# A change to a kernel

A Trainium2 kernel in raw Bass. Each change is traced through the code before it is run; then its result is given, and at the end why.

## The inputs

From the reference program:

~~~python
kernel_name = 'mk_prb_d2_jaxref_r8_6015a4'
~~~

The reference program's inputs, by name, type and shape:

~~~text
L0_attn_x: float32 [1, 2048, 128]
L0_attn_W: float32 [128]
L0_attn_U: float32 [128]
L0_attn_time_mix_k: float32 [1, 1, 128]
L0_attn_time_mix_v: float32 [1, 1, 128]
L0_attn_time_mix_r: float32 [1, 1, 128]
L0_attn_Wk: float32 [128, 128]
L0_attn_Wv: float32 [128, 128]
L0_attn_Wr: float32 [128, 128]
L0_attn_Wo: float32 [128, 128]
L0_ffn_wr: float32 [128, 8]
L0_ffn_br: float32 [8]
L0_ffn_w1: float32 [8, 128, 512]
L0_ffn_b1: float32 [8, 512]
L0_ffn_w2: float32 [8, 512, 128]
L0_ffn_b2: float32 [8, 128]
L1_attn_w_qkv: float32 [128, 384]
L1_attn_w_out: float32 [128, 128]
L1_ffn_W_r: float32 [128, 128]
L1_ffn_W_k: float32 [128, 128]
L1_ffn_W_v: float32 [128, 128]
L1_ffn_mu_r: float32 [128]
L1_ffn_mu_k: float32 [128]
~~~

## The kernel

This version passes the check below. Parts that the changes do not touch are left out, as marked.

~~~python
import concourse.bass as bass
from concourse import mybir
from contextlib import ExitStack
import math
def two_layer_kernel(nc: bass.Bass, x, vecs, w_t, router_w, router_b, expert_w1, expert_w2, expert_b1, expert_b2, w_qkv, w_out, out):
    fp32, bf16, fp16 = mybir.dt.float32, mybir.dt.bfloat16, mybir.dt.float16
    i32, u32 = mybir.dt.int32, mybir.dt.uint32
    ALU, ACT, AX = mybir.AluOpType, mybir.ActivationFunctionType, mybir.AxisListType
    P = 128
    T, C = x.shape[1], x.shape[2]
    NT = T // P
    CH = 512
    NC = T // CH
    TPC = CH // P
    E = router_w.shape[1]
    F = expert_w1.shape[2]
    NF = F // P
    RING = 3
    MT = NT + E - 1
    YE = 8
    XT = 4
    LEAD = 12
    LAST = MT - 3
    ROUND = 1.5 * 2.0 ** 23
    H, HD = 16, 8
    G, HG = 4, 4
    NKT = T // P
    NQ = T // CH
    assert NQ == NC == G == 4
    SCALE = float(HD) ** -0.5
    UNIT = 2.0 ** 23
    SPLIT = (2.0 ** 12 * SCALE / math.log(2.0), 2.0 ** 11)
    NEG = -1e38
    KV, KM = NKT - 1, NKT - 2
    NV = 6
    TILES = HG * NKT - NV
    W = 3
    PR = 5
    GROUPS = NQ * G
    V_STEPS = ((4, 6, 8, 10, 13, 15), (4, 7, 9, 11, 13, 15), (5, 7, 9, 11, 13, 15))
    V_ORDER = (((KV, 0), (KV, 1), (KV, 3), (KM, 1), (KV, 2), (KM, 0)),
               ((KV, 2), (KV, 0), (KV, 1), (KV, 3), (KM, 1), (KM, 0)),
               ((KV, 1), (KV, 2), (KV, 0), (KM, 1), (KM, 0), (KV, 3)))
    V_ORDER_FIRST = ((KV, 0), (KV, 3), (KV, 2), (KV, 1), (KM, 0), (KM, 1))
    V_STEPS_FIRST = (11, 12, 13, 14, 15, 18)
    NORMS_UNIT, BOUND_UNIT, VALUE_UNITS = 1, 2, (3, 6)
    FLAG_EXP = 16
    EARLY = 4
    KEY_BANK = (0, 3, 3, 5)
    QUERY_BANK = (1, 4, 4, 3)
    NORM_BANK = (6, 6, 6, 7)
    V_VALUES = (6, 8, 7)
    MIX_UNITS = (10, 13)
    MIX_FIRST = (13, 15)
    MIX_TILES = (10, 11, 12, 13)
    EXP_BIAS = 1013283008.0
    EXP_POLY = (-1.57029483e-01, 1.23106585e+01, 2.30538527e+01, 3.76799112e+01)
    EPS = 1e-5
    SAFE = 226.0
    x_t = x.rearrange("a (n p) c -> p (a n) c", p=P)
    out_t = out.rearrange("a (n p) c -> p (a n) c", p=P)
    rows = nc.dram_tensor("rows", (T, C), fp32, kind="Internal").ap()
    rows_t = rows.rearrange("(p n) c -> p n c", n=NT)
    moe = nc.dram_tensor("moe", (T, C), fp32, kind="Internal").ap()
    moe_t = moe.rearrange("(p n) c -> p n c", n=NT)
    NB = 4
    HR = NB * HD
    KONE = 2.0 ** 15
    SHIFT = -0.5 * SCALE * UNIT / math.log(2.0) / (HD * KONE)
    wide_qk = nc.dram_tensor("wide_qk", (2, C, T), fp32, kind="Internal").ap()
    wide_y = nc.dram_tensor("wide_y", (C, T), fp32, kind="Internal").ap()
    ctx = ExitStack()
    with ctx:
        def sb(name, shape, dt=fp32):
            return ctx.enter_context(nc.sbuf_tensor(name, shape, dt))
        def sem(name):
            return ctx.enter_context(nc.semaphore(name))
        psum = ctx.enter_context(nc.psum_tensor("psum", [P, 8, CH], fp32))
# ... lines 79 to 87 left out
        before = sb("before", [P, P])
# ... lines 89 to 112 left out
        VW = NV // 2 * CH
# ... lines 114 to 199 left out
        S = {n: sem(n) for n in names}
# ... lines 201 to 212 left out
        done_out = sem("done_out")
        def tiles_before(k):
            return 0 if k == 0 else HG * NKT + (k - 1) * TILES
        ALL = tiles_before(GROUPS)
        TRIPLES = (ALL + W - 1) // W
        BRANCH = tiles_before((NQ - 1) * G) // W
        assert BRANCH * W == tiles_before((NQ - 1) * G)
        def score_bank(n):
            return 0 if n < EARLY else W * ((n - EARLY + 1) % 2)
        def qk_bank(s, j):
            return bank[KEY_BANK[j] if s else QUERY_BANK[j]]
        def v_tiles(k):
            return V_ORDER[(k - 1) % 3] if k > 1 else V_ORDER_FIRST
        v_at = {tiles_before(k) // W + (V_STEPS[k % 3] if k else V_STEPS_FIRST)[t]: (k + 1, t)
                for k in range(GROUPS - 1) for t in range(NV)}
        def tile_at(m):
            if m < HG * NKT:
                return 0, m // HG, m % HG
            k, i = divmod(m - HG * NKT, TILES)
            kt, h = divmod(i, HG)
            return (k + 1, kt, h) if kt < KM else (k + 1, kt, h + 2)
        def products_at(m):
            k, kt, h = tile_at(m)
            return k * NKT + kt + (1 if k and kt >= V_VALUES[k % 3] else 0)
        def units_in(k):
            return NKT if k == 0 else NKT - 1
        def unit_end(k, u):
            return min(tiles_before(k) + HG * u + HG - 1, tiles_before(k + 1) - 1)
        def y_bank(i):
            return bank[0 if i >= LAST and (i - LAST) % 2 == 0 else 1]
        block = ctx.enter_context(nc.Block())
        @block.sync
        def _(sp):
# ... lines 246 to 260 left out
            def load_w1(i, s):
                e = sp.value_load(te[0:1, bass.ds(i, 1)], min_val=0, max_val=E - 1)
                sp.dma_start(w1[:, s, :], expert_w1[bass.ds(e, 1), :, :].rearrange("a p n -> p (a n)")).then_inc(w1_in[s], 16)
# ... lines 264 to 282 left out
            def stack(s, g, c, done, pieces=(0, 1)):
                for b, k in ((0, 0), (1, s), (2, 1 - s)):
                    if k in pieces:
                        sp.dma_start(stacks[s][b::NB, g, c], piece[HG * HD * g:HG * HD * (g + 1), s, k, c]).then_inc(done, 16)
            def head_shifts(g, c, done):
                n = (c.stop - c.start) // (2 * P)
                sp.dma_start(q_stack[NB - 1::NB, g, c].rearrange("p (n t) -> p n t", t=2 * P),
                             shift_row[:, g, :].unsqueeze(1).to_broadcast([HR, n, 2 * P])).then_inc(done, 16)
            for j in range(NC):
# ... lines 292 to 302 left out
                if j == 2:
                    sp.wait_ge(S["rows_set"], G)
                    for g in range(G):
                        head_shifts(g, slice(0 if g else CH, T), q_in[g] if g else q_rest_in)
            sp.wait_ge(S["piece_ready"], 2 * NC)
            def pack(r, g):
                sp.wait_ge(S["y_ready"], r * G + g + 2)
                for h in range(HG):
                    sp.dma_start(yT[32 * g + HD * h:32 * g + HD * (h + 1), bass.ds(r * CH, CH)],
                                 y_g[32 * h:32 * h + HD, g % 2, :]).then_inc(y_packed[g % 2], 16)
            def store(j):
                sp.wait_ge(S["x1_ready"], NC + j + 1)
                sp.dma_start(out_t[:, TPC * j:TPC * (j + 1), :], xs[:, TPC * j:TPC * (j + 1), :]).then_inc(done_out, 16)
# ... lines 316 to 343 left out
            def last_block():
                pack(NQ - 1, 0)
                pack(NQ - 1, 1)
                store(0)
                store(1)
                pack(NQ - 1, 2)
                store(2)
                for half in range(2):
                    n = TPC * (NC - 1) + half * TPC // 2
                    sp.wait_ge(S["x1_ready"], 2 * NC + half)
                    sp.dma_start(out_t[:, n:n + TPC // 2, :], xs[:, n:n + TPC // 2, :]).then_inc(done_out, 16)
                sp.wait_ge(done_out, 16 * (NC + 1))
# ... lines 356 to 374 left out
            def step(ins):
                n[0] += 1
                ins.then_inc(S["pool_step"], 1)
            def settle():
                pool.wait_ge(S["pool_step"], n[0])
# ... lines 380 to 401 left out
            def rsqrt(j):
                pool.wait_ge(S["ln_var"], j + 1)
                g = slice(TPC * (j % NC), TPC * (j % NC) + TPC)
                pool.tensor_tensor(rstd[:, g], veps[:, g], halves[:, g], ALU.pow).then_inc(S["ln_rstd"], 1)
                pool.wait_ge(S["ln_rstd"], j + 1)
# ... lines 407 to 415 left out
            def heads(matrix, n, first):
                by_head = matrix.rearrange("r (h d) -> r h d", h=n)
                step(pool.affine_select(out=by_head, in_=by_head, compare_op=ALU.not_equal, fill=SHIFT,
                                        base=first, pattern=[[-1, n], [0, HD]], channel_multiplier=1))
# ... lines 420 to 432 left out
            def mix_weight(j, w, v):
                step(pool.tensor_scalar(mix[:, j, 0, :], wts[:, w, :], vec[:, v:v + 1], None, ALU.mult))
                settle()
                pool.tensor_tensor(mix[:, j, 1, :], wts[:, w, :], mix[:, j, 0, :], ALU.subtract).then_inc(S["mix_ready"], 1)
# ... lines 437 to 443 left out
            def take(i):
                pool.indirect_dma_start(xr[i], None, rows, bass.IndirectOffsetOnAxis(ap=take_row[:, i:i + 1], axis=0),
                                        bounds_check=T - 1, oob_is_err=False).then_inc(rows_in[i // 3], 16)
            def put(i):
                pool.wait_ge(S["moe_y_ready"], i + 1)
                pool.indirect_dma_start(moe, bass.IndirectOffsetOnAxis(ap=put_row[:, i:i + 1], axis=0),
                                        ye[:, i % YE, :], None, bounds_check=T - 1, oob_is_err=False).then_inc(moe_out[i % YE // 2], 16)
# ... lines 451 to 468 left out
            def square(j):
                pool.wait_ge(S["relu_ready"], j + 1)
                c = slice(CH * j, CH * (j + 1))
                pool.tensor_tensor(buf_a[:, c], buf_a[:, c], buf_a[:, c], ALU.mult).then_inc(S["kact_ready"], 1)
# ... lines 473 to 475 left out
        def _(act):
# ... lines 477 to 481 left out
            def copy_k(j):
                act.wait_ge(S["k_mm"], j + 1)
                act.activation(kf[:, CH * j:CH * (j + 1)], bank[2 + j % 3], ACT.Copy).then_inc(S["k_ready"], 1)
            def copy_vr(j):
                c = slice(CH * j, CH * (j + 1))
                act.wait_ge(S["v_mm"], j + 1)
                act.activation(vf[:, c], bank[2 + (NC + 2 * j) % 3], ACT.Copy).then_inc(S["v_ready"], 1)
                act.wait_ge(S["r_mm"], j + 1)
                act.activation(ef[:, c], bank[2 + (NC + 2 * j + 1) % 3], ACT.Exp, scale=-1.0).then_inc(S["e_ready"], 1)
            def wkv_relus(j):
                c = slice(CH * j, CH * (j + 1))
                act.wait_ge(S["wkv_args"], j + 1)
                act.activation(arg[:, j, 2, :], dd[:, c], ACT.Relu)
                act.activation(arg[:, j, 3, :], dd[:, c], ACT.Relu, scale=-1.0).then_inc(S["wkv_relus"], 1)
            def wkv_exps(j):
                act.activation(arg[:, j, 0:2, :], arg[:, j, 0:2, :], ACT.Exp)
                act.wait_ge(S["wkv_relus"], j + 1)
                act.activation(arg[:, j, 2:4, :], arg[:, j, 2:4, :], ACT.Exp, scale=-1.0).then_inc(S["wkv_exps"], 1)
# ... lines 500 to 504 left out
            def copy_xT(i):
                act.wait_ge(S["moe_xT_mm"], i + 1)
                act.activation(xrT[:, i % XT, :], bank[0][:, 0:P], ACT.Copy).then_inc(S["moe_xT_ready"], 1)
            def choice(i):
                return act.value_load(te[0:1, i:i + 1], min_val=0, max_val=E - 1)
            def gelu(i):
                s, e = i % RING, expert[i]
                act.wait_ge(S["moe_h_mm"], i + 1)
                for f in range(NF):
                    g = act.activation(hT[:, s, f * P:(f + 1) * P], bank[5 + s][:, f * P:(f + 1) * P], ACT.Gelu,
                                       bias=b1[:, bass.ds(e * NF + f, 1)])
                g.then_inc(S["moe_h_ready"], 1)
                if i + 1 < MT:
                    expert[i + 1] = choice(i + 1)
            def copy_y(i):
                act.wait_ge(S["moe_y_mm"], i + 1)
                if i >= YE and i % 2 == 0:
                    act.wait_ge(moe_out[i % YE // 2], 32 * (i // YE))
                act.activation(ye[:, i % YE, :], y_bank(i)[:, 0:C], ACT.Copy).then_inc(S["moe_y_ready"], 1)
# ... lines 524 to 549 left out
            def copy_turned(j):
                act.wait_ge(S["xT_mm"], NC + j + 1)
                act.activation(xnT[:, 1 + CH * j:1 + CH * (j + 1)], bank[5], ACT.Copy).then_inc(S["xT_ready"], 1)
            def copy_first_v():
                act.wait_ge(S["v2_mm"], 1)
                act.wait_ge(S["v_ones"], 1)
                act.activation(v_aug[:, 0:TPC, :, 0:HD], bank[2].rearrange("p (t h d) -> p t h d", t=TPC, h=H),
                               ACT.Copy).then_inc(S["v_aug_ready"], 1)
            def split(j, s):
                if s and j >= 2:
                    act.wait_ge(S["norm_mm"], 2 * (j - 1))
                act.wait_ge(S["k2_mm" if s else "q_mm"], j + 1)
                act.activation(piece[:, s, 0, CH * j:CH * (j + 1)], qk_bank(s, j), ACT.Copy, scale=SPLIT[s]).then_inc(S["high_ready"], 1)
                act.activation(sq[:, j % 2, s, :], qk_bank(s, j), ACT.Square).then_inc(S["sq_ready"], 1)
            act.activation(probe[:, :], decay[:, :], ACT.Exp).then_inc(S["probed"], 1)
            def gate(j):
                act.wait_ge(S["fr_mm"], j + 1)
                act.activation(buf_b[:, CH * j:CH * (j + 1)], bank[7 - j % 2], ACT.Tanh, scale=0.5).then_inc(S["fe_ready"], 1)
            def wide_attention():
                with act.Fori(0, G) as g:
                    with act.Fori(0, NQ) as r:
                        with act.Fori(0, NKT) as kt:
                            act.wait_ge(S["wide_scores"], g * (NQ * NKT) + r * NKT + kt + 1)
                            act.wait_ge(S["wide_pv"], g * (NQ * NKT) + r * NKT + kt + 1)
                            act.activation(wide_probs, psum[:, 0:HG, :], ACT.Exp, scale=SCALE).then_inc(S["wide_exp"], 1)
            def exps(n):
                act.wait_ge(S["scores_mm"], n + 1)
                if n >= PR:
                    act.wait_ge(S["pv_mm"], products_at(W * (n - PR) + W - 1) + 1)
                b, s, w = score_bank(n), W * (n % PR), min(W, ALL - W * n)
                act.activation(pair_probs[:, s:s + w, :], psum[:, b:b + w, :], ACT.Exp,
                               scale=math.log(2.0) / UNIT).then_inc(S["exps_done"], 1)
# ... lines 582 to 601 left out
            for k in range((NQ - 1) * G):
                for n in range(tiles_before(k) // W if k else FLAG_EXP, tiles_before(k + 1) // W):
                    exps(n)
                    if G < k <= 2 * G and n == tiles_before(k) // W:
                        gate(k - 1 - G)
            with act.If(narrow):
                for n in range(BRANCH, TRIPLES):
                    exps(n)
            with act.Else():
                wide_attention()
        @block.vector
        def _(dve):
            n = [0]
            def step(ins):
                n[0] += 1
                ins.then_inc(S["dve_step"], 1)
            def settle():
                dve.wait_ge(S["dve_step"], n[0])
            def tile_stats(j):
                row_stats(j)
                row_sums(j)
            def row_stats(j):
                for t in range(TPC * j, TPC * j + TPC):
                    step(dve.bn_stats(stats[:, t, :], xs[:, t, :]))
            def row_sums(j):
                settle()
                for t in range(TPC * j, TPC * j + TPC):
                    step(dve.bn_aggr(mv[:, t, :], stats[:, t, :]))
                settle()
                g = slice(TPC * j, TPC * j + TPC)
                dve.tensor_scalar(veps[:, g], mv[:, g, 1], EPS, None, ALU.add).then_inc(S["ln_var"], 1)
            def normalise(j, turn):
                dve.wait_ge(S["ln_rstd"], turn * NC + j + 1)
                for t in range(TPC * j, TPC * j + TPC):
                    last = dve.tensor_scalar(xn[:, t, 0:C], xs[:, t, :], mv[:, t, 0:1], rstd[:, t:t + 1], ALU.subtract, ALU.mult)
                last.then_inc(S["xn_ready"], 1)
# ... lines 638 to 713 left out
            def rows_known():
                known = bank[7][:, 0:MT]
                dve.wait_ge(S["place_mm"], 1)
                dve.tensor_scalar(take_row[:, :], known, -1.0, 0.0, ALU.add, ALU.max).then_inc(S["rows_known"], 1)
                step(dve.tensor_scalar(empty[:, :], known, 0.0, 2.0 * T, ALU.is_equal, ALU.mult))
                settle()
                dve.scalar_tensor_tensor(put_row[:, :], known, -1.0, empty[:, :], ALU.add, ALU.max).then_inc(S["rows_known"], 1)
# ... lines 721 to 760 left out
            def add_moe(j):
                xj = xs[:, TPC * j:TPC * (j + 1), :].rearrange("p n c -> p (n c)")
                dve.wait_ge(moe_in[j], 16)
                settle()
                step(dve.tensor_tensor(xj, xj, buf_b[:, CH * j:CH * (j + 1)], ALU.add))
                settle()
                dve.sem_inc(S["x1_ready"], 1)
            def norm_max(j):
                dve.wait_ge(S["norm_mm"], 2 * j + 2)
                dve.tensor_reduce(nmax[:, j:j + 1], bank[NORM_BANK[j]][0:64, :], AX.X, ALU.max).then_inc(S["norms_read"], 1)
            def norm_best():
                dve.wait_ge(S["norms_read"], NC)
                dve.tensor_reduce(nbest[:, :], nmax[:, :], AX.X, ALU.max).then_inc(S["norms_set"], 1)
            def low_piece(j, s):
                c = slice(CH * j, CH * (j + 1))
                dve.wait_ge(S["high_ready"], 2 * j + 2 - s)
                dve.wait_ge(S["sq_ready"], 2 * j + 2 - s)
                dve.scalar_tensor_tensor(piece[:, s, 1, c], qk_bank(s, j), SPLIT[s], piece[:, s, 0, c],
                                         ALU.mult, ALU.subtract).then_inc(S["piece_ready"], 1)
            def shifts():
                dve.wait_ge(S["shift_mm"], 1)
                step(dve.tensor_copy(shift[:, :], bank[7][:, 0:1]))
                dve.tensor_copy(row_shift[:, :], bank[7][0:HR, 1:1 + G]).then_inc(S["shift_known"], 1)
            def copy_v(j):
                dve.wait_ge(S["v2_mm"], j + 1)
                dve.tensor_copy(v_aug[:, TPC * j:TPC * (j + 1), :, 0:HD],
                                bank[7].rearrange("p (t h d) -> p t h d", t=TPC, h=H)).then_inc(S["v_aug_ready"], 1)
# ... lines 788 to 861 left out
            def relu(j):
                dve.wait_ge(S["fk_mm"], j + 1)
                dve.tensor_scalar(buf_a[:, CH * j:CH * (j + 1)], bank[7 - j % 2], 0.0, None, ALU.max).then_inc(S["relu_ready"], 1)
            def mixing_v(j):
                c = slice(CH * j, CH * (j + 1))
                dve.wait_ge(S["fkv_mm"], j + 1)
                dve.wait_ge(S["fe_ready"], j + 1)
                dve.scalar_tensor_tensor(buf_b[:, c], buf_b[:, c], 1.0, bank[7 - j % 2], ALU.add, ALU.mult).then_inc(S["z_ready"], 1)
# ... lines 870 to 883 left out
            def finish(j):
                xj = xs[:, TPC * j:TPC * (j + 1), :].rearrange("p n c -> p (n c)")
                dve.wait_ge(S["proj_mm"], j + 1)
                dve.tensor_tensor(xj, xj, bank[7 - j % 2], ALU.add).then_inc(S["x1_ready"], 1)
            def v_read(k, t):
                c = t // 3
                dve.wait_ge(S["v_scores"], NV * (k - 1) + t + 1)
                if k > 1:
                    dve.wait_ge(S["v_done"], 2 * (k - 2) + c + 1)
                dve.tensor_scalar(v_bits[c][:, CH * (t % 3):CH * (t % 3 + 1)], bank[6 + k % 2], EXP_BIAS, 0.0,
                                  ALU.add, ALU.max).then_inc(S["v_read"], 1)
            def v_mantissa(k, c):
                dve.wait_ge(S["v_read"], NV * (k - 1) + 3 * (c + 1))
                dve.wait_ge(S["v_done"], 2 * (k - 1) + c)
                step(dve.tensor_scalar(v_mant.bitcast(i32), v_bits[c], 0x7fffff, 0x3f800000, ALU.bitwise_and, ALU.bitwise_or))
            def v_exponent(c):
                settle()
                step(dve.tensor_scalar(v_bits[c], v_bits[c], 0x7f800000, None, ALU.bitwise_and))
            def v_split(k, c):
                v_mantissa(k, c)
                v_exponent(c)
            def v_term(i):
                settle()
                step(dve.scalar_tensor_tensor(v_sum, v_sum if i else v_mant, EXP_POLY[i], v_mant, ALU.add, ALU.mult))
            def v_scale(k, c):
                settle()
                if k > 1:
                    dve.wait_ge(S["pv_mm"], NKT * (k - 1))
                dve.scalar_tensor_tensor(v_exp[k % 2][c], v_sum, EXP_POLY[3], v_bits[c].bitcast(fp32), ALU.add, ALU.mult).then_inc(S["v_done"], 1)
            def mix_step(k):
                r, g = divmod(k, G)
                if r == 0:
                    relu(g)
                if r == 2:
                    mixing_v(g)
                if r == 3:
                    finish(g)
# ... lines 921 to 1004 left out
        def _(pe):
            pe.wait_ge(S["ident_ready"], 1)
            def transposes(j, turn):
                pe.wait_ge(S["xn_ready"], turn * NC + j + 1)
                if turn == 0 and j >= 2:
                    pe.wait_ge(S["xT_ready"], j - 1)
                if turn == 1 and j:
                    pe.wait_ge(S["xT_ready"], NC + j)
                for t in range(TPC):
                    mm = pe.transpose(bank[5 if turn else j % 2][:, P * t:P * (t + 1)], xn[:, TPC * j + t, 0:C], ident[:, :])
                mm.then_inc(S["xT_mm"], 1)
            def router(j):
                pe.wait_ge(S["xT_ready"], j + 1)
                for t in range(TPC * j, TPC * (j + 1)):
                    mm = pe.matmul(bank[5][:, E * t:E * (t + 1)], xnT[:, 1 + P * t:1 + P * (t + 1)], rw[:, :], start=True, stop=True)
                return mm
            def fill(n, b=7):
                for _ in range(n):
                    pe.matmul(bank[b][:, 0:P], ones[:, :], ones[:, :], start=True, stop=True)
# ... lines 1024 to 1036 left out
            def mixed(b, w, j, done):
                pe.matmul(bank[b], mix[:, w, 0, :], xnT[:, 1 + CH * j:1 + CH * (j + 1)], start=True, stop=False)
                pe.matmul(bank[b], mix[:, w, 1, :], xnT[:, CH * j:CH * (j + 1)], start=False, stop=True).then_inc(done, 1)
            def keys(j):
                if j == 3:
                    pe.wait_ge(S["k_ready"], 1)
                mixed(2 + j % 3, 0, j, S["k_mm"])
            def values_in(j):
                if j == 0:
                    pe.wait_ge(S["k_ready"], 2)
                if j == 1:
                    pe.wait_ge(S["k_ready"], 4)
                if j >= 2:
                    pe.wait_ge(S["e_ready"], j - 1)
                mixed(2 + (NC + 2 * j) % 3, 1, j, S["v_mm"])
            def gates_in(j):
                if j == 0:
                    pe.wait_ge(S["k_ready"], 3)
                else:
                    pe.wait_ge(S["v_ready"], j)
                mixed(2 + (NC + 2 * j + 1) % 3, 2, j, S["r_mm"])
# ... lines 1058 to 1082 left out
            def expert_bias(j):
                pe.matmul(bank[2 + j], hotT[:, P * j:P * (j + 1)], b2, start=True, stop=False)
# ... lines 1085 to 1092 left out
            def turn_x(i):
                if i % 3 == 0:
                    pe.wait_ge(rows_in[i // 3], 16 * min(3, MT - i))
                if i:
                    pe.wait_ge(S["moe_xT_ready"], i)
                pe.transpose(bank[0][:, 0:P], xr[i], ident[:, :]).then_inc(S["moe_xT_mm"], 1)
            def up(i):
                s = i % RING
                pe.wait_ge(w1_in[s], 16 * (i // RING + 1))
                pe.wait_ge(S["moe_xT_ready"], i + 1)
                for f in range(NF):
                    mm = pe.matmul(bank[5 + s][:, P * f:P * (f + 1)], w1[:, s, P * f:P * (f + 1)], xrT[:, i % XT, :], start=True, stop=True)
                mm.then_inc(S["moe_h_mm"], 1)
# ... lines 1106 to 1139 left out
            def bound():
                pe.wait_ge(S["norms_set"], 1)
                pe.matmul(bank[7][0:1, 0:H], nbest[:, :], pairsum[:, :], start=True, stop=True).then_inc(S["flag_mm"], 1)
            def norms(j):
                pe.wait_ge(S["sq_ready"], 2 * j + 2)
                if 0 < j < NC - 1:
                    pe.wait_ge(S["norms_read"], j)
                if j == NC - 1:
                    pe.wait_ge(S["v_aug_ready"], 3)
                for s in range(2):
                    pe.matmul(bank[NORM_BANK[j]][32 * s:32 * s + 32, :], headsel[:, :], sq[:, j % 2, s, :], start=True, stop=True).then_inc(S["norm_mm"], 1)
            def value_tiles(j, tiles):
                for t in tiles:
                    k = TPC * j + t
                    mm = pe.matmul(bank[2 if j == 0 else 7][:, P * t:P * (t + 1)], xnT[:, 1 + P * k:1 + P * (k + 1)], wqkv[:, 2 * C:3 * C], start=True, stop=True)
                if tiles[-1] == TPC - 1:
                    mm.then_inc(S["v2_mm"], 1)
            def values(j):
                value_tiles(j, range(TPC))
            def keys_out(j):
                pe.wait_ge(S["xT_ready"], NC + j + 1)
                if j == 2:
                    pe.wait_ge(S["piece_ready"], 3)
                pe.matmul(qk_bank(1, j), wqkv[:, C:2 * C], xnT[:, 1 + CH * j:1 + CH * (j + 1)], start=True, stop=True).then_inc(S["k2_mm"], 1)
            def queries_out(j):
                if j >= 2:
                    pe.wait_ge(S["piece_ready"], j + 2)
                pe.matmul(qk_bank(0, j), wqkv[:, 0:C], xnT[:, 1 + CH * j:1 + CH * (j + 1)], start=True, stop=True).then_inc(S["q_mm"], 1)
            def wide_attention():
                pe.wait_ge(S["exps_done"], BRANCH)
                pe.wait_ge(S["acc_free"], (NQ - 1) * G + 2)
                for s in range(2):
                    if s:
                        pe.wait_ge(S["wide_copied"], s)
                    for j in range(NC):
                        mm = pe.matmul(bank[j], wqkv[:, s * C:(s + 1) * C], xnT[:, 1 + CH * j:1 + CH * (j + 1)], start=True, stop=True)
                    mm.then_inc(S["wide_mm"], 1)
                pe.wait_ge(S["wide_copied"], 2)
                pe.sem_inc(S["wide_pv"], 1)
                pe.sem_inc(S["wide_exp"], 1)
                with pe.Fori(0, G) as g:
                    pe.wait_ge(wide_in, g * 32 + 32)
                    pe.wait_ge(S["wide_y"], g * NQ + 1)
                    for t in range(NT):
                        for h in range(HG):
                            pe.wait_ge(S["wide_top"], g * (NT * HG) + (t * HG + h + 1))
                            pe.sem_inc(S["wide_pe"], 1)
                            for b in range(NC):
                                mm = pe.matmul(bank[b], q_aug[0:HD, h, t * P:(t + 1) * P], k_aug[0:HD, h, CH * b:CH * (b + 1)], start=True, stop=True)
                            mm.then_inc(S["wide_top_mm"], 1)
                    pe.wait_ge(S["wide_top"], g * (NT * HG) + (NT * HG + 1))
                    for t in range(NT):
                        mm = pe.transpose(bank[NC + t // TPC][0:HG, P * (t % TPC):P * (t % TPC + 1)], top[:, t, :], ident[:, :])
                    mm.then_inc(S["wide_turn"], 1)
                    pe.wait_ge(S["wide_shifts"], g + 1)
                    pe.wait_ge(S["wide_vs"], g + 1)
                    pe.wait_ge(wide_shift_in, g * (16 * HG) + 16 * HG)
                    pe.sem_inc(S["wide_pe"], 1)
                    with pe.Fori(0, NQ) as r:
                        for kt in range(NKT):
                            n = g * (NQ * NKT) + r * NKT + kt
                            pe.wait_ge(S["wide_exp"], n + 1)
                            pe.sem_inc(S["wide_pe"], 1)
                            for h in range(HG):
                                mm = pe.matmul(bank[h], k_aug[0:HD + 1, h, P * kt:P * (kt + 1)], q_aug[0:HD + 1, h, bass.ds(r * CH, CH)], start=True, stop=True)
                            mm.then_inc(S["wide_scores"], 1)
                            pe.wait_ge(S["wide_exp"], n + 2)
                            if kt == 0:
                                pe.wait_ge(S["wide_y"], g * NQ + r + 1)
                            for h in range(HG):
                                mm = pe.matmul(bank[6][32 * h:32 * h + HD + 1, :], wide_v[:, kt, h, :], wide_probs[:, h, :],
                                               start=(kt == 0), stop=(kt == NKT - 1))
                            mm.then_inc(S["wide_pv"], 1)
                pe.wait_ge(wide_y_in, 16)
                for j in range(NC):
                    project(j, j)
            def acc_ready(k):
                pe.wait_ge(S["acc_free"], k + 1)
                if k == 0:
                    pe.wait_ge(S["norms_read"], NC - 1)
                if k:
                    pe.wait_ge(S["v_read"], NV * k)
                    r, g = divmod(k - 1, G)
                    if r == 0:
                        pe.wait_ge(S["relu_ready"], g + 1)
                    if r == 1:
                        pe.wait_ge(S["fe_ready"], g + 1)
                    if r == 2:
                        pe.wait_ge(S["z_ready"], g + 1)
                    if r == 3:
                        pe.wait_ge(S["x1_ready"], NC + g + 1)
            def value(k, kt, h, p):
                return pe.matmul(bank[6 + k % 2][32 * h:32 * h + HD + 1, :], v_aug[:, kt, HG * (k % G) + h, :], p,
                                 start=(kt == 0), stop=(kt == (KM if k else KV)))
            def attend(k, kt):
                first = tiles_before(k) + HG * kt
                if k == 0 and kt % TPC == 0:
                    pe.wait_ge(S["v_aug_ready"], kt // TPC + 1)
                pe.wait_ge(S["exps_done"], (first + HG - 1) // W + 1)
                if kt == 0:
                    acc_ready(k)
                for h in range(HG):
                    mm = value(k, kt, h, pair_probs[:, (first + h) % (W * PR), :])
                mm.then_inc(S["pv_mm"], 1)
            def attend_v(k):
                pe.wait_ge(S["v_done"], 2 * k)
                for t in range(NV):
                    kt, h = v_tiles(k)[t]
                    if kt == KV:
                        mm = value(k, kt, h, v_exp[k % 2][t // 3][:, CH * (t % 3):CH * (t % 3 + 1)])
                mm.then_inc(S["pv_mm"], 1)
            def attend_mixed(k):
                last = tiles_before(k + 1) - 1
                pe.wait_ge(S["exps_done"], last // W + 1)
                for t in range(NV):
                    kt, h = v_tiles(k)[t]
                    if kt == KM:
                        value(k, kt, h, v_exp[k % 2][t // 3][:, CH * (t % 3):CH * (t % 3 + 1)])
                for h in range(2, HG):
                    mm = value(k, KM, h, pair_probs[:, (last - HG + 1 + h) % (W * PR), :])
                mm.then_inc(S["pv_mm"], 1)
            def score(k, kt, h, b):
                r, g = divmod(k, G)
                rows = slice(HR * h, HR * (h + 1))
                return pe.matmul(bank[b], k_stack[rows, g, P * kt:P * (kt + 1)],
                                 q_stack[rows, g, r * CH:(r + 1) * CH], start=True, stop=True)
            def v_scores(k, t):
                kt, h = v_tiles(k)[t]
                if t == 0:
                    pe.wait_ge(S["acc_free"], k + 1)
                    if k == 1:
                        pe.wait_ge(S["v_aug_ready"], NC)
                    if k < G:
                        pe.wait_ge(k_in[k], 16 * (NB - 1))
                        pe.wait_ge(q_in[k], 16 * NB)
                    if k == G:
                        pe.wait_ge(q_rest_in, 16 * NB)
                else:
                    pe.wait_ge(S["v_read"], NV * (k - 1) + t)
                score(k, kt, h, 6 + k % 2).then_inc(S["v_scores"], 1)
            def scores(n):
                if n == 0:
                    pe.wait_ge(S["shifted"], 1)
                    pe.wait_ge(S["v_aug_ready"], 1)
                if 1 <= n < EARLY:
                    pe.wait_ge(S["exps_done"], n)
                if n == EARLY:
                    pe.wait_ge(S["piece_ready"], 2 * NC)
                if n > EARLY:
                    pe.wait_ge(S["exps_done"], n - 1)
                for m in range(W * n, min(W * (n + 1), ALL)):
                    k, kt, h = tile_at(m)
                    if k == 0 and kt % TPC == 0 and h == 0:
                        pe.wait_ge(k_first_in[kt // TPC], 16 * (NB - 1))
                    mm = score(k, kt, h, score_bank(n) + m % W)
                mm.then_inc(S["scores_mm"], 1)
            def project_tile(b, j, t):
                k = TPC * j + t
                pe.matmul(bank[b][:, P * t:P * (t + 1)], yT[:, P * k:P * (k + 1)], wo1[:, :], start=True, stop=False)
                mm = pe.matmul(bank[b][:, P * t:P * (t + 1)], buf_b[:, P * k:P * (k + 1)], half_ident[:, :], start=False, stop=True)
                if t == TPC - 1:
                    mm.then_inc(S["proj_mm"], 1)
            def project(j, b):
                for t in range(TPC):
                    project_tile(b, j, t)
            def mix_half(b, w, j, half, done):
                if half == 0:
                    pe.matmul(bank[b], mix[:, w, 0, :], xnT[:, 1 + CH * j:1 + CH * (j + 1)], start=True, stop=False)
                else:
                    pe.matmul(bank[b], mix[:, w, 1, :], xnT[:, CH * j:CH * (j + 1)], start=False, stop=True).then_inc(done, 1)
            def channel_mix(k, i):
                r, g = divmod(k, G)
                b = 7 - k % 2
                if i == 0:
                    pe.wait_ge(S["v_read"], NV * (k + 1))
                if r == 0:
                    mix_half(b, 4, g, i, S["fk_mm"])
                if r == 1:
                    mix_half(b, 3, g, i, S["fr_mm"])
                if r == 2 and i == 0:
                    pe.wait_ge(S["kact_ready"], g + 1)
                    pe.matmul(bank[b], wts[:, 6, :], buf_a[:, CH * g:CH * (g + 1)], start=True, stop=True).then_inc(S["fkv_mm"], 1)
                if r == 3:
                    if i == 0:
                        for s in range(2):
                            pe.wait_ge(y_packed[s], 16 * HG * 2 * (g + 1) + 16)
                    project_tile(b, g, i)
            def extras(k, u):
                if k == 0 and u == NORMS_UNIT:
                    norms(NC - 1)
                if k == 0 and u == BOUND_UNIT:
                    bound()
                if k == 0 and u in VALUE_UNITS:
                    half = VALUE_UNITS.index(u)
                    pe.wait_ge(S["flag_ready"], 1)
                    value_tiles(NC - 1, range(2 * half, 2 * half + 2))
                mix_units = MIX_TILES if k // G == 3 else MIX_UNITS if k else MIX_FIRST
                if k + 1 < GROUPS and u in mix_units:
                    channel_mix(k, mix_units.index(u))
                if k and u == V_VALUES[k % 3]:
                    attend_v(k)
            def step(n, unit):
                if n < TRIPLES:
                    scores(n)
                if n in v_at:
                    v_scores(*v_at[n])
                if n == EARLY - 1:
                    pe.wait_ge(S["v_aug_ready"], 2)
                    values(2)
                lag = 2 if EARLY <= n < EARLY + 3 else 1
                k, u, ahead = unit
                while k < GROUPS and unit_end(k, u) < W * (n - lag):
                    if not ahead:
                        extras(k, u)
                    if k and u == NKT - 2:
                        attend_mixed(k)
                    else:
                        attend(k, u)
                    k, u, ahead = (k, u + 1, False) if u + 1 < units_in(k) else (k + 1, 0, False)
                if (k, u) == unit[:2] and not ahead and k < GROUPS and n >= 2:
                    extras(k, u)
                    ahead = True
                return k, u, ahead
            def last_block():
                unit = ((NQ - 1) * G, 0, False)
                for n in range(BRANCH + 2, TRIPLES + 2):
                    unit = step(n, unit)
                pe.wait_ge(y_packed[0], 16 * HG * NQ * 2 + 16)
                pe.wait_ge(y_packed[1], 16 * HG * (2 * NQ - 1) + 16)
                pe.wait_ge(S["exps_done"], TRIPLES)
                packed = HG * HD * (G - 1)
                for t in range(TPC):
                    k = TPC * (NQ - 1) + t
                    pe.matmul(bank[t][:, 0:C], buf_b[:, P * k:P * (k + 1)], half_ident[:, :], start=True, stop=False)
                    pe.matmul(bank[t][:, 0:C], yT[0:packed, P * k:P * (k + 1)], wo1[0:packed, :], start=False, stop=False)
                pe.wait_ge(S["wo_last_in"], 16 * HG)
                for half in range(2):
                    pe.wait_ge(S["tail_step"], 4 * half + 4)
                    for t in range(half * TPC // 2, (half + 1) * TPC // 2):
                        mm = pe.matmul(bank[t][:, 0:C], y_g[:, 1, P * t:P * (t + 1)], wo_last[:, :], start=False, stop=True)
                    mm.then_inc(S["proj_mm"], 1)
            pe.wait_ge(S["x1_ready"], 1)
            fill(10)
            transposes(0, 1)
            keys_out(0)
            queries_out(0)
            transposes(1, 1)
            values(0)
            norms(0)
            keys_out(1)
            pe.wait_ge(S["norms_read"], 1)
            pe.matmul(bank[7][:, 0:1], head_of[:, :], nmax[:, 0:1], start=True, stop=True)
            for g in range(G):
                mm = pe.matmul(bank[7][0:HR, 1 + g:2 + g], head_row[:, HR * g:HR * (g + 1)], nmax[:, 0:1], start=True, stop=True)
            mm.then_inc(S["shift_mm"], 1)
            queries_out(1)
            transposes(2, 1)
            scores(0)
            keys_out(2)
            norms(1)
            queries_out(2)
            scores(1)
            values(1)
            transposes(3, 1)
            norms(2)
            scores(2)
            keys_out(3)
            queries_out(3)
            unit = (0, 0, False)
            for n in range(3, BRANCH + 2):
                if n == 24:
                    narrow = pe.value_load(flag[0:1, 0:1], min_val=0, max_val=1)
                unit = step(n, unit)
            assert unit[:2] == ((NQ - 1) * G, 0)
            with pe.If(narrow):
                last_block()
            with pe.Else():
                wide_attention()
_OUTS = [((1, 2048, 128), "float32")]
def kernel(**inputs):
    import numpy as np
    import concourse.bacc as bacc
    from concourse import mybir as mb
    from concourse.bass_utils import run_bass_kernel_spmd as run
    a = {k: np.asarray(v) for k, v in inputs.items()}
    flat = lambda v: np.reshape(v, (-1,))
    vecs = np.stack([flat(a[k]) for k in ("L0_attn_W", "L0_attn_U", "L0_attn_time_mix_k", "L0_attn_time_mix_v",
                                          "L0_attn_time_mix_r", "L1_ffn_mu_r", "L1_ffn_mu_k")], axis=1)
    w_t = np.concatenate([a[k].T for k in ("L0_attn_Wk", "L0_attn_Wv", "L0_attn_Wr", "L0_attn_Wo",
                                           "L1_ffn_W_r", "L1_ffn_W_k", "L1_ffn_W_v")], axis=1)
    w1, b1, w2 = a["L0_ffn_w1"], a["L0_ffn_b1"], a["L0_ffn_w2"]
    e, f, h = w2.shape
    w2r = np.transpose(np.reshape(w2, (e, f // 128, 128, h)), (0, 2, 1, 3)).reshape(e, 128, f // 128 * h)
    b1r = np.transpose(np.reshape(b1, (e, f // 128, 128)), (0, 2, 1))
    expert_b1 = np.transpose(b1r, (1, 0, 2)).reshape(128, -1)
    arrays = {"in_x": a["L0_attn_x"], "in_vecs": vecs, "in_w_t": w_t, "in_router_w": a["L0_ffn_wr"],
              "in_router_b": a["L0_ffn_br"], "in_expert_w1": w1, "in_expert_w2": w2r, "in_expert_b1": expert_b1,
              "in_expert_b2": np.reshape(a["L0_ffn_b2"], (1, -1)),
              "in_w_qkv": a["L1_attn_w_qkv"], "in_w_out": a["L1_attn_w_out"]}
    arrays = {k: np.ascontiguousarray(v) for k, v in arrays.items()}
    nc = bacc.Bacc("TRN2", target_bir_lowering=False, num_devices=1)
    args = [nc.dram_tensor(k, v.shape, mb.dt.from_np(v.dtype), kind="ExternalInput").ap() for k, v in arrays.items()]
    for i, (shape, dtype) in enumerate(_OUTS):
        args.append(nc.dram_tensor(f"out_{i}", shape, mb.dt.from_np(np.dtype(dtype)), kind="ExternalOutput").ap())
    two_layer_kernel(nc, *args)
    r = run(nc, [arrays], core_ids=[0])
    return r.results[0]["out_0"]
~~~

## The check

Each version is built for the chip and then run in the instruction-level simulator with its race detector on. The run must end, and the outputs must be finite and agree with the reference within bounds. A version can fail by a data race, a semaphore race, a deadlock, NaN or inf, wrong values, a read of memory that it has not written, or a refusal by the build. The simulator fills memory that was never written with NaN and refuses most reads of bytes that still belong to an earlier tile.

## Change 1, to the kernel above

~~~diff
--- before.py
+++ after.py
@@ -1346,7 +1346,7 @@
                 if n == EARLY - 1:
                     pe.wait_ge(S["v_aug_ready"], 2)
                     values(2)
-                lag = 2 if EARLY <= n < EARLY + 3 else 1
+                lag = 2 if EARLY <= n < BRANCH else 1
                 k, u, ahead = unit
                 while k < GROUPS and unit_end(k, u) < W * (n - lag):
                     if not ahead:
~~~

### Trace

1. The diff has one hunk. In PE `step`, `lag` becomes 2 for every `EARLY <= n < BRANCH`, where it was 2 only for n = 4..6. It touches no buffer, bank, semaphore or shape directly. It moves the `attend`, `attend_mixed` and `extras` calls relative to `scores(n)` and `v_scores(*v_at[n])` on the PE queue.

2. Constants: TILES = 4·16 − 6 = 58. `tiles_before(12)` = 64 + 11·58 = 702, so BRANCH = 234; ALL = 934, TRIPLES = 312. Lag 2 therefore now covers n = 4..233, and steps 7..233 change.

3. Does the later attend starve the `pair_probs` ring? `exps(n)` waits for `pv_mm` of tile 3(n−5)+2 = 3n−13, whose unit ends by 3n−10. PE first blocks on that exponential at `scores(n+2)`, which waits `exps_done` for n+1. By then step n+1 has attended every unit with end below 3(n−1) = 3n−3. Since 3n−10 < 3n−3, the ring of five triples still moves. The slots are guarded by the same `pv_mm` wait.

4. Does the loop still end where the assert wants? At n = 235 the lag is 1 and the limit is 702. Unit (11, 14) ends at 701 and is taken; unit (12, 0) ends at 705 and is not. The assert holds.

5. Middle trip, group 1: `tiles_before(1)//W` = 21. Unit (0, 15) ends at 63 and is attended at n = 24 (limit 66). `v_scores(2, 0)` comes at n = 25 and waits `acc_free` 3. Group 0's last product is already ahead of it on PE. The DVE code that raises `acc_free` is in the left-out lines (`divide`, `group`), so nothing more is claimed. `channel_mix` in later groups waits for `v_read`, and a larger lag only places it after more `v_scores`.

6. Group 0 has another ordering: `extras(0, 6)` issues the second half of `values(3)`. `VALUE_UNITS = (3, 6)`, and `if tiles[-1] == TPC - 1` raises `v2_mm` only for tiles 2 and 3, hence only at u = 6. Meanwhile `V_STEPS_FIRST[0]` = 11 gives `v_at[11] = (1, 0)`. `v_scores(1, 0)` runs `pe.wait_ge(S["v_aug_ready"], NC)`, which is 4. Is `extras(0, 6)` on the queue before step 11's `v_scores`?

7. Old schedule. At n = 6 the limit is 12 and units through 2 are done. At n = 7 (limit 18) unit 3, ending at 15, runs. At n = 8 (limit 21) unit 4 runs. At n = 9 (limit 24) unit 5, ending at 23, runs. At n = 10 the limit is 27 and unit 6 ends at 27, so nothing advances. Then `(k, u) == unit[:2] and not ahead` holds and `extras(0, 6)` is issued. Step 11 finds its producer already ahead of it.

8. New schedule:
   - n = 7: limit 15, unit 3 ends at 15, no advance; `extras(0, 3)` is issued ahead.
   - n = 8: limit 18, unit 3 is attended.
   - n = 9: limit 21, unit 4 (end 19) is attended.
   - n = 10: limit 24, unit 5 (end 23) is attended and the current unit becomes (0, 6). The entry unit was (0, 5), so the ahead test fails and `extras(0, 6)` is not issued.
   - n = 11: `scores(11)`, then `v_scores(1, 0)`, come before the while loop.

9. Can `v_aug_ready` reach 4 without `extras(0, 6)`? `copy_first_v` gives one, and `copy_v(j)` waits `v2_mm` for j+1 and gives one each for j = 1, 2, 3. `v2_mm` rises in `values(0)`, `values(1)`, `values(2)` (at n = 3) and the u = 6 half. Without the last it stays at 3, `copy_v(3)` waits for 4, and `v_aug_ready` stays at 3. The other printed waits agree with this count: `norms(3)` asks 3, and `attend(0, 12)` asks 4.

10. PE stands at the wait for 4, with the matmuls that would lead to it behind that wait in its own instruction stream. The Trainium skill describes the PE reorder as an LDWEIGHTS pull-ahead only, with MATMULs kept in program order, so the later value matmuls cannot pass. DVE waits for `v2_mm`, and ACT soon waits for `scores_mm`, which stops rising after `scores(11)`. This closes the cycle on every schedule.

11. The steady ring and final assert close, but group 0 is stuck at step 11, long before any output. No race or value fault is met earlier in the printed lines. The forecast is a deadlock: PE waits on `v_aug_ready` >= 4 ahead of its own `value_tiles(3, 2..3)`.

Verdict before the run: it deadlocks (chance of passing: 3 in 100).

### Result

The version deadlocked.

~~~text
DeadlockException: Deadlock detected!
simulate(): machine quiescent with 13 timeline(s) still parked — deadlock:
  Core 0: DVE waits for PE, PE waits for DVE.
  The program has branches, so an instruction said to be still to come may never run.
  Core 0: DVE is stuck at I-3488 (TensorCopy, kernel.py:786): v2_mm (Sem152) is 3 and must be >= 4. PE I-6173 (Matmult, kernel.py:1154) would add 1, but comes 3 instructions after I-6169, where PE is stuck.
  Core 0: PE is stuck at I-6169 (EventSemaphore, just before kernel.py:1264): v_aug_ready (Sem164) is 3 and must be >= 4. DVE I-3488 (TensorCopy, kernel.py:786) would add 1, but DVE is stuck at it.
  Core 0: PL is stuck at I-1018 (TensorTensor, kernel.py:472): relu_ready 
~~~

## Trying a fix

Steps 6 to 10 found this: PE I-6169 is `v_scores(1, 0)` wanting `v_aug_ready` 4; I-6173 is the u = 6 half of `values(3)`, DVE I-3488 its `copy_v(3)`. That half must precede step 11; unit 5 provides this and keeps the whole lag range.

~~~diff
--- before.py
+++ after.py
@@ -44,5 +44,5 @@
     V_ORDER_FIRST = ((KV, 0), (KV, 3), (KV, 2), (KV, 1), (KM, 0), (KM, 1))
     V_STEPS_FIRST = (11, 12, 13, 14, 15, 18)
-    NORMS_UNIT, BOUND_UNIT, VALUE_UNITS = 1, 2, (3, 6)
+    NORMS_UNIT, BOUND_UNIT, VALUE_UNITS = 1, 2, (3, 5)
     FLAG_EXP = 16
     EARLY = 4
~~~

At n = 10 unit (0, 5), ending at 23 under limit 24, enters the loop and issues the half before `v_scores(1, 0)`. The remaining risk is a second wait hidden later: ACT's `gate` needs `fr_mm` before PE meets `scores(N + 3)`, where N is the group's first triple. Unit 13 is reached by N + 2 in all four groups, as at n = 100 for N = 98. Left-out DVE order is the smaller risk. Chance of passing: 87 in 100.

The patched version passed the check.

The pass confirms that the early half of `values(3)` frees step 11 and that no second wait blocks the full lag range; it was not run on a chip. The patch cures the fault and keeps `EARLY <= n < BRANCH` whole. It gives up only the old place of that half, which now precedes `attend(0, 5)`. Later entries in `V_STEPS_FIRST` may be another place to mend, but that was not tried, and the DVE order that it would have to fit is in left-out lines.

## Why change 1 failed

An engine cannot pass its own unmet wait, so a producer must stand ahead of that wait in its stream; the message shows this rule. The Trainium skill adds that PE pulls only LDWEIGHTS ahead while MATMULs keep program order. Before the change the ahead branch protected these lines: it issued `extras(0, 6)` at n = 10. A chip would hang too (not run).

The trace in hindsight. The forecast was right. Steps 8 to 10 decided it, and they hold. The open point of step 5, `acc_free` under the larger lag in later groups, rested on left-out DVE lines; the patched version keeps lag 2 for n = 4..233 and passes, so in the simulator it does not deadlock. That pass also agrees with the ring and assert arithmetic of steps 3 and 4.

To carry over. When a change delays work in a software-pipelined PE stream, replay the affected steps by hand, the first group included, and check that each producer hung on a unit, here `extras(0, 6)`, is still issued before the wait in the same stream that needs it, directly or through another engine.
